# A change to a kernel

A Trainium2 kernel in Tile. Each change is traced through the code before it is run; then its result is given, and at the end why.

## The reference

~~~python
import numpy as np
import jax
import jax.numpy as jnp
def _softmax(x, axis=-1):
    return jax.nn.softmax(x, axis=axis)
def _gelu(x):
    return jax.nn.gelu(x, approximate=True)
def _silu(x):
    return jax.nn.silu(x)
def _sigmoid(x):
    return jax.nn.sigmoid(x)
def _layernorm(x, axis=-1, eps=1e-05):
    m = jnp.mean(x, axis=axis, keepdims=True)
    v = jnp.var(x, axis=axis, keepdims=True)
    return (x - m) / jnp.sqrt(v + eps)
def _scatter_add(tgt, idx, src, axis=0):
    return tgt.at[idx].add(src)
def _segment_sum(src, seg, n):
    return jax.ops.segment_sum(src, seg, n)
kernel_name = 'mk_gnn_ffn_d1_gnn_r8_ff7541'
def setup_inputs(seed: int=0):
    np.random.seed(seed)
    _w = jnp.asarray
    def _rec_inputs():
        import jax
        import jax.numpy as jnp
        _gk = jax.random.key(seed)
        x = -8.776e-05 + 1 * jax.random.normal(jax.random.fold_in(_gk, 1), (1250, 512), jnp.float32)
        _s = jax.random.randint(jax.random.fold_in(_gk, 2), (20000,), 0, 1250, jnp.int32)
        _d = jax.random.randint(jax.random.fold_in(_gk, 3), (20000,), 0, 1250, jnp.int32)
        _loop = jnp.arange(1250, dtype=jnp.int32)
        src = jnp.concatenate([_s, _d, _loop])
        dst = jnp.concatenate([_d, _s, _loop])
        _o = jnp.argsort(dst, stable=True)
        src = src[_o]
        dst = dst[_o]
        return (x, src, dst)
    x, src, dst = _rec_inputs()
    def _L0_gnn_setup():
        import jax, jax.numpy as jnp
        import numpy as np
        N, E, D = (1250, 20000, 512)
        def _graph_conv_max(x, src, dst, W_rel, b, W_root):
            agg = jax.ops.segment_max(x[src], dst, num_segments=N)
            agg = jnp.where(jnp.isfinite(agg), agg, 0.0)
            return agg @ W_rel.T + b + x @ W_root.T
        key = jax.random.key(seed)
        ks = jax.random.split(key, 8)
        x = jax.random.normal(ks[0], (N, D), dtype=jnp.float32)
        edge_index = jax.random.randint(ks[1], (2, E), 0, N, dtype=jnp.int64)
        s = 1.0 / np.sqrt(D)
        W1_rel = jax.random.uniform(ks[2], (D, D), jnp.float32, -s, s)
        b1 = jax.random.uniform(ks[3], (D,), jnp.float32, -s, s)
        W1_root = jax.random.uniform(ks[4], (D, D), jnp.float32, -s, s)
        W2_rel = jax.random.uniform(ks[5], (D, D), jnp.float32, -s, s)
        b2 = jax.random.uniform(ks[6], (D,), jnp.float32, -s, s)
        W2_root = jax.random.uniform(ks[7], (D, D), jnp.float32, -s, s)
        return {'x': x, 'edge_index': edge_index, 'W1_rel': W1_rel, 'b1': b1, 'W1_root': W1_root, 'W2_rel': W2_rel, 'b2': b2, 'W2_root': W2_root}
    _L0_gnn_all = _L0_gnn_setup()
    _L0_gnn_in = {k: v for k, v in _L0_gnn_all.items() if k in ('W1_rel', 'b1', 'W1_root', 'W2_rel', 'b2', 'W2_root')}
    del _L0_gnn_all
    def _L0_ffn_setup():
        import jax, jax.numpy as jnp
        import numpy as np
        B, T, D = (4, 1024, 512)
        E, F, CAP = (8, 256, 512)
        key = jax.random.key(seed)
        ks = jax.random.split(key, 6)
        s = 0.02
        return {'x': jax.random.normal(ks[0], (B, T, D), dtype=jnp.float32), 'Wr': jax.random.normal(ks[1], (D, E), dtype=jnp.float32) * s, 'W1': jax.random.normal(ks[2], (E, D, F), dtype=jnp.float32) * s, 'b1': jax.random.normal(ks[3], (E, F), dtype=jnp.float32) * s, 'W2': jax.random.normal(ks[4], (E, F, D), dtype=jnp.float32) * s, 'b2': jax.random.normal(ks[5], (E, D), dtype=jnp.float32) * s}
    _L0_ffn_all = _L0_ffn_setup()
    _L0_ffn_in = {k: v for k, v in _L0_ffn_all.items() if k in ('Wr', 'W1', 'b1', 'W2', 'b2')}
    del _L0_ffn_all
    return {'x': x, 'src': src, 'dst': dst, 'L0_gnn_W1_rel': _L0_gnn_in['W1_rel'], 'L0_gnn_b1': _L0_gnn_in['b1'], 'L0_gnn_W1_root': _L0_gnn_in['W1_root'], 'L0_gnn_W2_rel': _L0_gnn_in['W2_rel'], 'L0_gnn_b2': _L0_gnn_in['b2'], 'L0_gnn_W2_root': _L0_gnn_in['W2_root'], 'L0_ffn_Wr': _L0_ffn_in['Wr'], 'L0_ffn_W1': _L0_ffn_in['W1'], 'L0_ffn_b1': _L0_ffn_in['b1'], 'L0_ffn_W2': _L0_ffn_in['W2'], 'L0_ffn_b2': _L0_ffn_in['b2']}
def reference(x, src, dst, L0_gnn_W1_rel, L0_gnn_b1, L0_gnn_W1_root, L0_gnn_W2_rel, L0_gnn_b2, L0_gnn_W2_root, L0_ffn_Wr, L0_ffn_W1, L0_ffn_b1, L0_ffn_W2, L0_ffn_b2):
    import jax
    import jax.numpy as jnp
    def _L0_gnn_ref(x, edge_index, W1_rel, b1, W1_root, W2_rel, b2, W2_root):
        import jax, jax.numpy as jnp
        import numpy as np
        N, E, D = (1250, 20000, 512)
        def _graph_conv_max(x, src, dst, W_rel, b, W_root):
            agg = jax.ops.segment_max(x[src], dst, num_segments=N)
            agg = jnp.where(jnp.isfinite(agg), agg, 0.0)
            return agg @ W_rel.T + b + x @ W_root.T
        src, dst = (edge_index[0], edge_index[1])
        h = jax.nn.relu(_graph_conv_max(x, src, dst, W1_rel, b1, W1_root))
        h = jax.nn.relu(_graph_conv_max(h, src, dst, W2_rel, b2, W2_root))
        return h
    def _L0_ffn_ref(x, Wr, W1, b1, W2, b2):
        import jax, jax.numpy as jnp
        import numpy as np
        B, T, D = (4, 1024, 512)
        E, F, CAP = (8, 256, 512)
        Bb, Tt, Dd = x.shape
        N = Bb * Tt
        C = min(CAP, N)
        x_flat = x.reshape(N, Dd)
        logits = x_flat @ Wr
        probs = jax.nn.softmax(logits, axis=0)
        vals, idx = jax.lax.top_k(probs.T, C)
        selected = x_flat[idx]
        h = jax.nn.gelu(jnp.einsum('ecd,edf->ecf', selected, W1) + b1[:, None, :], approximate=False)
        out_e = jnp.einsum('ecf,efd->ecd', h, W2) + b2[:, None, :]
        weighted = vals[..., None] * out_e
        output = jnp.zeros_like(x_flat).at[idx.reshape(-1)].add(weighted.reshape(-1, Dd))
        return output.reshape(Bb, Tt, Dd)
    edge_index = jnp.stack([src, dst])
    x = x + _L0_gnn_ref(_layernorm(x, axis=-1), edge_index, L0_gnn_W1_rel, L0_gnn_b1, L0_gnn_W1_root, L0_gnn_W2_rel, L0_gnn_b2, L0_gnn_W2_root)
    x = x + _L0_ffn_ref(_layernorm(x, axis=-1)[None], L0_ffn_Wr, L0_ffn_W1, L0_ffn_b1, L0_ffn_W2, L0_ffn_b2)[0]
    return x
_drawn_inputs = setup_inputs
def setup_inputs(seed=0):
    import zlib
    import numpy as np
    out = dict(_drawn_inputs(seed))
    spreads = {}
    factors = {'L0_gnn_b1': 6.703,
     'L0_gnn_b2': 3.95,
     'L0_ffn_Wr': 8.0,
     'L0_ffn_W1': 8.0,
     'L0_ffn_b1': 64.0,
     'L0_ffn_W2': 8.0,
     'L0_ffn_b2': 64.0}
    for name, (base, spread) in spreads.items():
        noise = np.random.default_rng([zlib.crc32(name.encode()), seed]).standard_normal(out[name].shape)
        drawn = base * np.exp(spread * noise) if base else spread * noise
        out[name] = jnp.asarray(drawn.astype(out[name].dtype))
    for name, factor in factors.items():
        out[name] = (out[name] * factor).astype(out[name].dtype)
    return out
~~~

## The kernel

This version passes the check below. Parts that the changes do not touch are left out, as marked.

~~~python
from contextlib import ExitStack
import concourse.bass as bass
import concourse.tile as tile
from concourse import mybir
from concourse.bass import ds
from concourse.masks import make_identity
from concourse._compat import with_exitstack
F32 = mybir.dt.float32
I32 = mybir.dt.int32
BF16 = mybir.dt.bfloat16
AF = mybir.ActivationFunctionType
ALU = mybir.AluOpType
AX = mybir.AxisListType
PSUM = bass.MemoryType.PSUM
DRAM = bass.MemoryType.DRAM
P = 128
# ... lines 17 to 19 left out
    def __init__(self, tc, engine):
        self.tc, self.engine = tc, engine
# ... lines 22 to 28 left out
def fast_gnn(tc, ctx, sh, io, y_d):
# ... lines 30 to 32 left out
    TN, NT = sh["TN"], len(sh["rows"])
    N, D = x.shape
    KC = D // P
    LE = src.shape[1]
    NE = P * LE
    EPS = 1e-5
    BN, NB, BR = TN, NT, TN + 1
    C = NB * BR
    R = 2
    NR = NB * R
    K0 = 7
    LINES = 6
    TB = 3
    CAPS = (34, 15, 12, 11, 9, 8, 7, 5, 4, 2)
    W = 64
    NBIN = 40
    G = 4
    FRW = max(w for w in range(64, 200) if NE % w == 0)
    NF = NE // FRW
    dram = ctx.enter_context(tc.tile_pool(name="fdram", bufs=1, space=DRAM))
    keep = ctx.enter_context(tc.tile_pool(name="fkeep", bufs=1))
    dve, act, pe, pool, sp = (InOrder(tc, e) for e in (nc.vector, nc.scalar, nc.tensor, nc.gpsimd, nc.sync))
    key_d = dram.tile([1, NE + W], F32, name="key_d")
    table_d = [dram.tile([C + 2, D], F32, name=f"table{i}_d") for i in range(2)]
# ... lines 57 to 59 left out
    late_d = dram.tile([N, D], F32, name="ovf_d")
    acc = keep.tile([P, NT, D], F32, name="acc")
    ohs = keep.tile([P, NT, NR * TN], BF16, name="ohs")
    yT = ohs.rearrange("p t n -> p (t n)")[:, :2 * KC * N].bitcast(F32).rearrange("p (c n) -> p c n", c=KC)
    xh = keep.tile([P, NT, 3, D], BF16, name="xh")
    flag_i = keep.tile([1, 1], I32, name="flag_i")
    gctx = ctx.enter_context(ExitStack())
    gw = gctx.enter_context(tc.tile_pool(name="gw", bufs=1))
    gk = gctx.enter_context(tc.tile_pool(name="gwork", bufs=2))
    hp = gctx.enter_context(tc.tile_pool(name="hist", bufs=4))
    small = gctx.enter_context(tc.tile_pool(name="small", bufs=3))
    ps_t = gctx.enter_context(tc.tile_pool(name="ps_t", bufs=2, space=PSUM))
    ps_m = gctx.enter_context(tc.tile_pool(name="ps_m", bufs=2, space=PSUM))
    ps_q = gctx.enter_context(tc.tile_pool(name="ps_q", bufs=2, space=PSUM))
# ... lines 74 to 78 left out
    scratch = hp.tile([P, G * D], F32, name="hb")
# ... lines 80 to 86 left out
    for k, (t0, t1) in enumerate(((0, 3), (3, 6), (6, NT))):
# ... lines 88 to 92 left out
    taken = [0]
# ... lines 94 to 106 left out
    slot_i = gw.tile([P, NT], I32, name="slot_i")
    nat_i = gw.tile([P, NT, K0], I32, name="nat_i")
    for whole in (q_i, first_i, slot_i, nat_i):
# ... lines 110 to 123 left out
    after = borrowed(TN)
# ... lines 125 to 147 left out
    negrow = gk.tile([P, D], F32, name="line", bufs=LINES)[0:1, :]
    pool.memset(negrow, NEGT)
    zerorow = gk.tile([P, D], F32, name="line", bufs=LINES)[0:1, :]
    pool.memset(zerorow, 0.0)
    negh = gk.tile([P, D], F32, name="line", bufs=LINES)[0:1, :].bitcast(BF16)
# ... lines 153 to 155 left out
    for k in range(3):
        part = negh[:, :D] if k == 0 else negh[:, D:]
        sp.dma_start(xh[BN:BR, :, k, :], part.unsqueeze(1).to_broadcast([1, NT, D]))
    for tab in table_d:
        sp.dma_start(tab[:C, :].rearrange("(b r) d -> r b d", r=BR)[BN:BR],
                          negrow[:, :].unsqueeze(1).to_broadcast([1, NT, D]))
        sp.dma_start(tab[C:C + 1, :], negrow)
# ... lines 163 to 169 stand in the diff
        weights[layer][:2] = wroot, brow
    def load_rel(layer):
        wrel = gw.tile([P, KC, D], F32, name="wrel", bufs=1)
        sp.dma_start(wrel, io[f"w{layer + 1}_rel_t"].rearrange("(c p) n -> p c n", p=P))
        weights[layer][2] = wrel
    load_root(0)
    def stored(dest, rows):
        for p0, p1 in SPLIT:
            sp.dma_start(dest[p0:p1, :], rows[p0:p1])
    fr_f = gw.tile([1, NF], F32, name="fr_f")
    dve.tensor_copy(fr_f, fr_i)
    pfr = ps_m.tile([P, D], F32, name="pm")
# ... lines 182 to 194 left out
    found = hp.tile([P, G * D], F32, name="hb").bitcast(I32)[:, :NT * FRW].rearrange(
        "p (t j) -> p t j", j=FRW)
# ... lines 197 to 226 left out
    def parts(t, row, r1):
        act.copy(xh[:TN, t, 0, :], row)
        yield
        dve.tensor_sub(r1, row, xh[:TN, t, 0, :])
        act.copy(xh[:TN, t, 1, :], r1)
        yield
        dve.tensor_sub(xh[:TN, t, 2, :], r1, xh[:TN, t, 1, :])
        yield
    def parts_by_pe(t, row):
        act.copy(xh[:TN, t, 0, :], row)
        yield
        for k in (1, 2):
            pm = ps_m.tile([P, D], F32, name="pm")
# ... lines 240 to 244 left out
    def turned(rows, dest):
        pt = ps_t.tile([P, KC, P], F32, name="pt")
        for c in range(KC):
            pe.transpose(pt[:, c, :TN], rows[:, c * P:(c + 1) * P], ident[:TN, :TN])
        act.copy(dest, pt[:, :, :TN])
    rows_ahead = {}
    def fetch_row(layer, t):
        if t < NT:
            rows_ahead[t] = row = gk.tile([P, D], F32, name="ahead", bufs=4)
            sp.dma_start(row[:TN], table_d[layer][t * BR:t * BR + TN, :])
    ahead = {}
    def fetch_root(layer, t):
        if t < NT:
            ahead[t] = rl = gk.tile([P, D], F32, name="ahead", bufs=4)
            sp.dma_start(rl[:TN], root_d[layer][t * TN:(t + 1) * TN, :])
# ... lines 260 to 270 stand in the diff
        yield
        for c in range(KC):
            pe.matmul(pm[:TN], hT[:, c, :], wr[:, c, :], start=False, stop=(c == KC - 1))
            yield
        rt = gk.tile([P, D], F32, name="line", bufs=LINES)
        act.copy(rt[:TN], pm[:TN])
        sp.dma_start(root_d[layer][t * TN:(t + 1) * TN, :], rt[:TN])
# ... lines 278 to 299 left out
    first = gw.tile([P, NT], F32, name="first")
# ... lines 301 to 307 left out
    pnx = ps_m.tile([P, D], F32, name="pm")
# ... lines 309 to 315 left out
    over = gw.tile([P, NT], F32, name="over")
# ... lines 317 to 319 left out
    left = gw.tile([P, NT], F32, name="left")
# ... lines 321 to 326 left out
        cand = hp.tile([P, G * D], F32, name="hb")[:, :NB * TB * W].rearrange(
            "p (b t w) -> p b t w", t=TB, w=W)
# ... lines 329 to 351 left out
        for t, _ in lts:
# ... lines 353 to 372 left out
    def onehots(t):
        ob = ohs[:BR, t, :]
        dve.tensor_scalar(ob, ob, iota_p[:BR], None, op0=ALU.is_equal)
    def gathers(rows):
        hb = hp.tile([P, G * D], F32, name="hb").rearrange("p (g d) -> p g d", g=G)
        for k, (table, *idx) in enumerate(rows):
            table, idx = (table, idx[0]) if len(idx) == 1 else (table_d[table], late_i[idx[0]][:, idx[1]:idx[1] + 1])
            pool.indirect_dma_start(
                out=hb[:, k, :], out_offset=None, in_=table[:, :],
                in_offset=bass.IndirectOffsetOnAxis(ap=idx, axis=0))
        return hb, len(rows)
    def wide():
        return gk.tile([P, 2, D], F32, name="wide", bufs=2)
    def merged(hb_g, aw, fresh):
        hb, g = hb_g
        if g == 4 and fresh:
            dve.tensor_max(aw[:TN], hb[:TN, 0:2, :], hb[:TN, 2:4, :])
            return
        assert not fresh
        if g == 4:
            dve.tensor_max(hb[:TN, 0:2, :], hb[:TN, 0:2, :], hb[:TN, 2:4, :])
        if g == 3:
            dve.tensor_max(hb[:TN, 0, :], hb[:TN, 0, :], hb[:TN, 2, :])
        if g == 1:
            dve.tensor_max(aw[:TN, 0, :], aw[:TN, 0, :], hb[:TN, 0, :])
        else:
            dve.tensor_max(aw[:TN], aw[:TN], hb[:TN, 0:2, :])
    def folded(aw, into):
        dve.tensor_max(into, aw[:TN, 0, :], aw[:TN, 1, :])
    def grouped(rows):
        return [rows[j:j + G] for j in range(0, len(rows), G)]
    def own(layer, t):
# ... lines 405 to 411 stand in the diff
    def own_early(t):
        aw = wide()
        for k, hb_g in enumerate(early[t]):
            merged(hb_g, aw, k == 0)
        folded(aw, acc[:TN, t, :])
    def fetch_early(t):
        early.append([gathers(rows) for rows in grouped(own(0, t))])
    for t0 in range(0, NT, TB):
        listed(t0, min(t0 + TB, NT))
        for t in range(4 * (t0 // TB), min(4 * (t0 // TB) + 4, NT), 2):
# ... lines 422 to 437 left out
    ptot = ps_m.tile([P, D], F32, name="pm")
    pe.matmul(ptot[:TN, :NBIN], ones_b[:TN, :], cum[:TN, NT, :], start=True, stop=True)
    pos = ps_m.tile([P, D], F32, name="pm")
# ... lines 441 to 450 left out
    at = borrowed(NT, NBIN)
# ... lines 452 to 494 left out
    def block_steps(with_own):
        for t in range(NT):
            for b in range(NB):
                pq = ps_q.tile([P, R, D], F32, name="pq")
                for r in range(R):
                    oh = ohs[:BR, t, (b * R + r) * TN:(b * R + r + 1) * TN]
                    for k in range(3):
                        pe.matmul(pq[:TN, r, :], oh, xh[:BR, b, k, :], start=(k == 0), stop=(k == 2))
                yield
                if b == 0:
                    acc2 = gk.tile([P, R, D], F32, name="acc2", bufs=2)
                    act.copy(acc2[:TN], pq[:TN])
                else:
                    dve.tensor_max(acc2[:TN], acc2[:TN], pq[:TN])
                if b == NB - 1:
                    if t in with_own:
                        folded(acc2, acc2[:TN, 0, :])
                        dve.tensor_max(acc[:TN, t, :], acc[:TN, t, :], acc2[:TN, 0, :])
                    else:
# ... lines 514 to 542 stand in the diff
                    lists.add(k)
# ... lines 544 to 551 stand in the diff
                dve.tensor_max(aw[:TN, 0, :], hb_g[0][:TN, 0, :], hb_g[0][:TN, 1, :])
                assert len(rows) == 2
                whole(aw, False)
                continue
# ... lines 556 to 576 stand in the diff
            ao = aw[:, 0, :]
            if both:
                ao = gk.tile([P, D], F32, name="line", bufs=LINES)
                folded(aw, ao[:TN])
            stored(late_d[i * TN:(i + 1) * TN, :], ao)
        for i in range(NT):
            parts_ = [[(layer, i, k) for k in range(CAPS[i])][j:j + G] for j in range(0, CAPS[i], G)]
            for k, rows in enumerate(parts_):
                whole = (lambda aw, both, i=i: kept(aw, both, i)) if k + 1 == len(parts_) else None
                groups.append((rows, i, k == 0, whole))
        return groups
    def conv(layer, t, agT):
        pm = ps_m.tile([P, D], F32, name="pm")
        for c in range(KC):
# ... lines 591 to 609 stand in the diff
        inverted(t, t + 1)
        yn = gk.tile([P, D], F32, name="line", bufs=LINES)
        normed(t, yn[:TN])
        stored(y_d[t * TN:(t + 1) * TN, :], yn)
# ... lines 614 to 699 stand in the diff
def general_gnn(tc, ctx, sh, io, y_d):
    nc = tc.nc
    x, src, dst = io["x"], io["src"], io["dst"]
    ident, ones_row, ones_col = sh["ident"], sh["ones_row"], sh["ones_col"]
    TN, rows = sh["TN"], sh["rows"]
    NT = len(rows)
    N, D = x.shape
    KC = D // P
    NP = NT * P
    LE = src.shape[1]
    NE = P * LE
    EPS = 1e-5
    G = 4
    keep = ctx.enter_context(tc.tile_pool(name="keep", bufs=1))
    dram = ctx.enter_context(tc.tile_pool(name="dram", bufs=1, space=DRAM))
    xs = keep.tile([P, NT, D], F32, name="xs")
    yT = keep.tile([P, KC, N], F32, name="yT")
    gctx = ctx.enter_context(ExitStack())
    keep = gctx.enter_context(tc.tile_pool(name="wkeep", bufs=1))
# ... lines 719 to 743 left out
    with tc.tile_pool(name="srt", bufs=1) as sp, tc.tile_pool(name="srt2", bufs=2) as sp2, \
            tc.tile_pool(name="srt_ps", bufs=1, space=PSUM) as pp:
# ... lines 746 to 806 left out
            at = sp2.tile([P, NP], F32, name="at")
# ... lines 808 to 819 left out
    with tc.tile_pool(name="seg", bufs=1) as sp, tc.tile_pool(name="seg2", bufs=2) as sp2, \
            tc.tile_pool(name="seg_ps", bufs=2, space=PSUM) as pp:
# ... lines 822 to 839 left out
        first = sp.tile([P, P], F32, name="first")
# ... lines 841 to 867 left out
            row = sp2.tile([P, LE], F32, name="row")
# ... lines 869 to 878 left out
    ps_m = gctx.enter_context(tc.tile_pool(name="gps_m", bufs=3, space=PSUM))
# ... lines 880 to 896 left out
    with tc.tile_pool(name="ggw", bufs=1) as gw, tc.tile_pool(name="ggwork", bufs=2) as gk, \
            tc.tile_pool(name="ghist", bufs=7) as hp:
# ... lines 899 to 908 left out
        def root_part(layer, t):
            wroot, brow, _ = weights[layer]
            r = rows[t]
            pm = ps_m.tile([P, D], F32, name="pm")
            for c in range(KC):
                nc.tensor.matmul(pm[:r], yT[:, c, t * P:t * P + r], wroot[:, c, :],
                                 start=(c == 0), stop=False)
            nc.tensor.matmul(pm[:r], ones_row[:, :r], brow, start=False, stop=True)
            nc.scalar.copy(rootp[:r, t, :], pm[:r])
        def walk(layer, table):
            hd = hist_d[layer]
            prev = None
            for j0 in range(0, LE, G):
                g = min(G, LE - j0)
                hb = hp.tile([P, G, D], F32, name="hb")
# ... lines 924 to 956 left out
        def conv(layer, t):
            flat = hist_d[layer].rearrange("p j d -> (p j) d")
            r = rows[t]
            ag = gk.tile([P, D], F32, name="ag", bufs=3)
            nc.gpsimd.indirect_dma_start(
                out=ag[:, :], out_offset=None, in_=flat,
                in_offset=bass.IndirectOffsetOnAxis(ap=end_i[:, t:t + 1], axis=0))
            nc.vector.tensor_scalar_mul(ag, ag, has[:, t:t + 1])
            agT = gk.tile([P, KC, P], F32, name="agT")
            transposed(t, ag, agT[:, :, :r])
            pm = ps_m.tile([P, D], F32, name="pm")
            for c in range(KC):
                nc.tensor.matmul(pm[:r], agT[:, c, :r], weights[layer][2][:, c, :],
                                 start=(c == 0), stop=(c == KC - 1))
            hs = gk.tile([P, D], F32, name="hs", bufs=3)
            nc.vector.tensor_add(hs[:r], pm[:r], rootp[:r, t, :])
            return hs
# ... lines 974 to 992 left out
        for t in range(NT):
# ... lines 994 to 997 left out
            yn = gk.tile([P, D], F32, name="xn", bufs=3)
            normalized(t, yn)
            nc.sync.dma_start(y_d[t * P:t * P + r, :], yn[:r])
            transposed(t, yn, yT[:, :, t * P:t * P + r])
    gctx.close()
    return xs, yT
DENSE = 1
SHIFTS = (26, 22, 18, 14, 10, 6, 2, 0)
def pinned(tc):
# ... lines 1007 to 1013 stand in the diff
        self.KC, self.FC = KC, FC = D // P, F // P
        TN, rows = sh["TN"], sh["rows"]
        NT, N = len(rows), sum(rows)
        self.R = R = P // E
        CC = min(512, N) // P
        self.taken = 0
        def take(n, dtype=F32, of=spare):
            words = n if dtype in (F32, I32) else (n + 1) // 2
            part = of[:, self.taken:self.taken + words]
            self.taken += words
            return part if dtype == F32 else part.bitcast(dtype)[:, :n]
# ... lines 1025 to 1033 stand in the diff
        self.cand = take(8, I32)
        self.thr = take(CC)
        self.ccs = take(CC)
        self.lanes_b = take(P, BF16)
        self.low = take(P, BF16)
# ... lines 1039 to 1070 stand in the diff
        pool.affine_select(out=alike_v, in_=alike_v, compare_op=ALU.is_ge, fill=0.0, base=0,
                           pattern=[[-R, E], [0, R]], channel_multiplier=1)
        pool.affine_select(out=alike_v, in_=alike_v, compare_op=ALU.is_ge, fill=0.0, base=R - 1,
                           pattern=[[R, E], [0, R]], channel_multiplier=-1)
        pool.memset(self.mask, 1.0)
        pool.affine_select(out=self.mask, in_=self.mask, compare_op=ALU.is_equal, fill=0.0, base=0,
                           pattern=[[-R, E]], channel_multiplier=1)
        pool.memset(self.ones, 1.0)
        pool.memset(self.low, 1.0)
        pool.affine_select(out=self.low, in_=self.low, compare_op=ALU.is_ge, fill=0.0, base=0,
                           pattern=[[1, P]], channel_multiplier=-1)
        CC = self.thr.shape[1]
# ... lines 1083 to 1089 left out
        pool.iota(self.pay.rearrange("p (t e) k -> p t e k", e=E)[:, :, :, 1], pattern=[[1, NT], [0, E]],
                  base=0, channel_multiplier=0, allow_small_or_imprecise_dtypes=True)
        dve.tensor_single_scalar(self.cand[:, 7:8], self.lane_i, 3, op=ALU.bitwise_and)
        dve.tensor_single_scalar(self.lane_i, self.lane_i, R - 1, op=ALU.bitwise_and)
        for i, shift in enumerate(SHIFTS[:-1]):
            dve.tensor_single_scalar(self.cand[:, i:i + 1], self.lane_i, shift, op=ALU.logical_shift_left)
    def logits(self, t, pl):
        dve, act, pe, pool, sp = self.engines
        r, TN, KC = self.sh["rows"][t], self.sh["TN"], self.KC
        E = self.sh["fw1"].shape[0]
        if not self.rep_made:
            self.rep_made = True
            for c in range(KC):
                act.copy(self.wr_rep[:, c], self.wr_s[:, c].unsqueeze(2).to_broadcast([P, E, self.R]))
# ... lines 1104 to 1109 stand in the diff
        k = e * self.FC + f
        self.engines[1].activation(self.hT[:, f, c0:c0 + w], ph[:, :w], AF.Gelu, bias=self.fb1_s[:, k:k + 1])
    def dense_steps(self):
        dve, act, pe, pool, sp = self.engines
        TN, rows, KC, FC = self.sh["TN"], self.sh["rows"], self.KC, self.FC
        NT = len(rows)
        cuts = [0, 4, 7, NT]
        for e in range(DENSE):
# ... lines 1118 to 1128 stand in the diff
                        if k == 1:
                            yield
                    if early:
                        self.waiting.append((e, f, c0, w, ph))
                    else:
                        self.hidden(e, f, c0, w, ph)
                    yield
            for t in range(NT):
                r = rows[t]
                po = self.bank()
                self.bias(po[:r], e, r)
                for f in range(FC):
                    pe.matmul(po[:r], self.hT[:, f, t * TN:t * TN + r], w2[:, f, :],
                              start=False, stop=(f == FC - 1))
                act.copy(self.res[e][:r, t, :], po[:r])
                yield
    def softmax(self):
        dve, act, pe, pool, sp = self.engines
        sm = self.sm
        dve.reduce_max(sm[:, 0:1], self.tops, axis=AX.X)
        dve.tensor_scalar_mul(sm[:, 1:2], sm[:, 0:1], -1.0)
        dve.memset(sm[:, 2:3], 0.0)
# ... lines 1151 to 1162 stand in the diff
            next(self.steps, None)
def expert_choice(tc, ctx, sh, xs, yT, y_d, out, head):
    nc = tc.nc
    dve, act, pe, pool, sp = pinned(tc)
    ident, rows, TN = sh["ident"], sh["rows"], sh["TN"]
    fw1, fw2 = sh["fw1"], sh["fw2"]
    E, D, F = fw1.shape
    N = out.shape[0]
    KC = D // P
    FC = F // P
    NT = len(rows)
    CAP = min(512, N)
    CC = CAP // P
    R = P // E
    NE = NT * E
    alike, cand, prob, pay = head.alike, head.cand, head.prob, head.pay
    beside = head.beside
    rp = ctx.enter_context(tc.tile_pool(name="route", bufs=1))
    rp2 = ctx.enter_context(tc.tile_pool(name="route2", bufs=2))
    fwp = ctx.enter_context(tc.tile_pool(name="fwp", bufs=3))
    ps_t = ctx.enter_context(tc.tile_pool(name="fps_t", bufs=2, space=PSUM))
    ps_m = ctx.enter_context(tc.tile_pool(name="fps_m", bufs=4, space=PSUM))
# ... lines 1185 to 1199 left out
    head.bias = bias
    head.bank = lambda: ps_m.tile([P, D], F32, name="pm")
    weights = {}
    def fetch(e):
        if e < E:
            w1 = fwp.tile([P, KC, F], F32, name="w1")
            sp.dma_start(w1, fw1[e].rearrange("(c p) f -> p c f", p=P))
            w2 = fwp.tile([P, FC, D], F32, name="w2")
            sp.dma_start(w2, fw2[e].rearrange("(c p) d -> p c d", p=P))
            weights[e] = (w1, w2)
# ... lines 1210 to 1217 left out
    base = rp.tile([P, 1], I32, name="base")
# ... lines 1219 to 1223 left out
    left = rp.tile([P, NT, E], F32, name="left_e")
    jk = rp.tile([P, N], F32, name="jk")
    bound = cand[:, 0:1]
    late = []
    for i, shift in enumerate(SHIFTS):
        cnt = rp2.tile([P, 1], F32, name="cnt")
        dve.tensor_scalar(jk, prob, bound.bitcast(F32), None, op0=ALU.is_ge,
                          op1=ALU.add, accum_out=cnt)
        sat = rp2.tile([P, 1], F32, name="sat")
# ... lines 1233 to 1245 stand in the diff
        if shift:
            ahead = rp2.tile([P, 1], I32, name="ahead_b")
            dve.tensor_tensor(ahead, base, cand[:, i + 1:i + 2], op=ALU.bitwise_or)
        unit = float(1 << shift)
        step_i = rp2.tile([P, 1], I32, name="step_i")
        dve.tensor_scalar(step_i, pn, unit if shift else 4.0 / R, -unit, op0=ALU.mult, op1=ALU.add)
        if shift:
            bound = rp2.tile([P, 1], I32, name="bound")
            dve.tensor_tensor(bound, ahead, step_i, op=ALU.bitwise_or)
            dve.tensor_tensor(base, base, step_i, op=ALU.bitwise_or)
        def add(step_i=step_i, h=halves[:, (0 if shift >= 14 else 1):(1 if shift >= 14 else 2)]):
            dve.scalar_tensor_tensor(h, step_i, 1.0, h, op0=ALU.mult, op1=ALU.add)
# ... lines 1258 to 1279 left out
        pr = ps_m.tile([P, D], F32, name="pm")
# ... lines 1281 to 1291 left out
    pt_ = ps_m.tile([P, D], F32, name="pm")
# ... lines 1293 to 1305 left out
    at = rp.tile([P, NT, E], F32, name="at")
# ... lines 1307 to 1309 left out
    over = rp.tile([P, NE, CC - 1], F32, name="over")
# ... lines 1311 to 1313 left out
    dve.reduce_sum(acol, over, axis=AX.X)
# ... lines 1315 to 1321 left out
    def listed(e):
# ... lines 1323 to 1332 left out
        got = rp2.tile([P, CC, 5], F32, name="got")
# ... lines 1334 to 1357 left out
    def expert(e, idx, val, ysel):
        w1, w2 = weights.pop(e)
# ... lines 1360 to 1366 left out
        hT = rp2.tile([P, FC, CAP], F32, name="hT")
        for f in range(FC):
            ph = ps_m.tile([P, D], F32, name="pm")
# ... lines 1370 to 1376 left out
            po = ps_m.tile([P, D], F32, name="pm")
# ... lines 1378 to 1393 left out
    made = listed(DENSE)
# ... lines 1395 to 1398 left out
    for e in range(DENSE, E):
# ... lines 1400 to 1406 left out
        if e + 1 < E:
            made = listed(e + 1)
# ... lines 1409 to 1429 left out
):
    nc = tc.nc
    N, D = x.shape
# ... lines 1433 to 1435 left out
    dram = ctx.enter_context(tc.tile_pool(name="ydram", bufs=1, space=DRAM))
# ... lines 1437 to 1443 left out
    sh = {"ident": ident, "ones_row": ones_row, "ones_col": ones_col,
          "wr": wr, "fw1": fw1, "fb1_t": fb1_t, "fw2": fw2, "fb2": fb2}
    TN = 125
    assert N % TN == 0
    fast = dict(TN=TN, rows=[TN] * (N // TN))
    wide = dict(TN=P, rows=[min(P, N - t * P) for t in range((N + P - 1) // P)])
    flags = const.tile([1, 1], I32, name="flags")
    with ExitStack() as st:
        xs, yT, flag_i, head = fast_gnn(tc, st, {**sh, **fast}, io, y_d[0])
        nc.vector.tensor_copy(flags, flag_i)
        expert_choice(tc, st, {**sh, **fast}, xs, yT, y_d[0], out, head)
    n_again = nc.values_load(flags[0:1, 0:1], min_val=0, max_val=1)
    with tc.For_i(0, n_again, 1):
        with ExitStack() as st:
# ... lines 1458 to 1470 stand in the diff
    import numpy as np
    import concourse.bacc as bacc
    from concourse.bass_utils import run_bass_kernel_spmd as run
    a = {k: np.asarray(v) for k, v in inputs.items()}
    n, d = a["x"].shape
    n_edges = a["src"].shape[0]
# ... lines 1477 to 1483 left out
    given = {
# ... lines 1485 to 1501 left out
    for name, v in given.items():
        v = np.ascontiguousarray(v)
        arrays[f"in_{name}"] = v
        args.append(nc.dram_tensor(f"in_{name}", v.shape, mybir.dt.from_np(v.dtype), kind="ExternalInput").ap())
    args.append(nc.dram_tensor("out_0", (n, d), F32, kind="ExternalOutput").ap())
# ... lines 1507 to 1510 left out
~~~

## The check

Each version is built for the chip and then run in the instruction-level simulator with its race detector on. The run must end, and the outputs must be finite and agree with the reference within bounds. A version can fail by a data race, a semaphore race, a deadlock, NaN or inf, wrong values, a read of memory that it has not written, or a refusal by the build. The simulator fills memory that was never written with NaN and refuses most reads of bytes that still belong to an earlier tile. Tile gives a tile its slot at its first write; tiles of one tag take their slots in the order in which the code first writes them, while other ready work may be reordered; a deadlock over slots is found when the kernel is built. The race detector takes semaphore waits and drains, with what follows from them, as order. Queue order serves between TensorE's matmuls and transposes, except in the row-tile case below; on another engine it does not order a compute instruction's write after an earlier compute instruction's read, whatever the distance. It also counts as data races, when nothing orders them, two engines on one PSUM bank and 32-partition quadrant, reads included; two matmuls from different row tiles of one tiling mode into one bank and quadrant; and two Pool instructions in which different Q7 cores both read or both write the same 16 partitions, the cores being counted from each operand's start partition. A wait on an engine's compute instruction covers its earlier compute instructions. Most reads of SBUF or PSUM bytes last written under another tensor's name are refused, padding included.

## Change 1, to the kernel above

~~~diff
--- before.py
+++ after.py
@@ -163,7 +163,7 @@
         sp.dma_start(tab[C + 1:C + 2, :], zerorow)
     weights = [[None] * 3, [None] * 3]
     def load_root(layer):
-        wroot = gw.tile([P, KC, D], F32, name="wroot", bufs=1)
+        wroot = keep.tile([P, KC, D], F32, name="wroot")
         sp.dma_start(wroot, io[f"w{layer + 1}_root_t"].rearrange("(c p) n -> p c n", p=P))
         brow = gw.tile([1, D], F32, name="brow", bufs=1)
         sp.dma_start(brow, io[f"b{layer + 1}"])
@@ -260,11 +260,11 @@
     def root_part(layer, t):
         wr, br, _ = weights[layer]
         hT = gk.tile([P, KC, TN], F32, name="turn", bufs=3)
-        turned(rows_ahead.pop(t)[:TN], hT)
-        if t + 3 < NT:
+        turned(rows_ahead.pop(t)[:TN] if layer == 0 else acc[:TN, t, :], hT)
+        if layer == 0 and t + 3 < NT:
             fetch_row(layer, t + 3)
-        else:
-            fetch_root(layer, t + 3 - NT)
+        elif t + 3 >= NT:
+            fetch_root(layer, order[layer][t + 3 - NT])
         yield
         pm = ps_m.tile([P, D], F32, name="pm")
         pe.matmul(pm[:TN], ones_row[:, :TN], br, start=True, stop=False)
@@ -405,7 +405,6 @@
         return [(table_d[layer], nat_i[:, t, k:k + 1]) for k in range(K0)]
     def back(t):
         return [(late_d, slot_i[:, t:t + 1])]
-    EARLY = 4
     KEPT = 3
     early = []
     begin_rows(half, NT)
@@ -514,29 +513,37 @@
                         folded(acc2, acc[:TN, t, :])
                 yield
     ROOT_PIECES = 2 + KC
+    LEAD = 6
     BEFORE = 4
     def in_turn(pieces):
         for piece in pieces:
             yield from piece
-    def first_phase(layer, lead, groups, lists, blocks, done):
-        roots = in_turn([root_part(layer, t) for t in range(NT)])
-        n_steps, given = NT * NB, 0
-        def step():
-            nonlocal done, given
-            if layer == 0 and done % NB == 4 and done // NB + 2 < NT:
-                onehots(done // NB + 2)
-            if layer == 0 and done == NB + 2:
+    class Blocks:
+        def __init__(self, layer, with_own, during):
+            self.layer, self.during = layer, during
+            self.steps = block_steps(with_own)
+            self.roots = in_turn([root_part(layer, t) for t in range(NT)])
+            self.done = self.given = self.base = 0
+        def step(self, roots=True):
+            if self.layer == 0 and self.done % NB == 4 and self.done // NB + 2 < NT:
+                onehots(self.done // NB + 2)
+            if self.layer == 0 and self.done == NB + 2:
                 own_early(2)
-            next(blocks)
-            done += 1
-            while given < done * ROOT_PIECES * NT // n_steps:
-                next(roots, None)
-                given += 1
-            next(blocks)
-        while done < lead:
-            step()
+            next(self.steps)
+            self.done += 1
+            while roots and self.given < (self.done - self.base) * ROOT_PIECES * NT // (self.during - self.base):
+                next(self.roots, None)
+                self.given += 1
+            next(self.steps)
+        def over(self):
+            return self.done == NT * NB
+    def first_part(layer, blocks, lists):
+        groups = late_groups(layer)
+        lead = blocks.done + BEFORE
+        if layer:
+            blocks.base = blocks.done
         for n, (rows, i, fresh, whole) in enumerate(groups):
-            due = lead + BEFORE + (n_steps - lead - BEFORE) * n // len(groups)
+            due = lead + (blocks.during - lead) * n // len(groups)
             for k in range(NT):
                 if len(lists) < min(n + 3, NT) and k not in lists:
                     late_list(k)
@@ -544,8 +551,8 @@
             if 2 * n > len(groups) and weights[layer][2] is None:
                 load_rel(layer)
             hb_g = gathers(rows)
-            while done < due:
-                step()
+            while blocks.done < due:
+                blocks.step()
             if fresh:
                 aw = wide()
             if len(rows) < 4 and fresh:
@@ -556,21 +563,13 @@
             merged(hb_g, aw, fresh)
             if whole:
                 whole(aw, True)
-        while done < n_steps:
-            step()
-        for _ in roots:
+        while blocks.done < blocks.during:
+            blocks.step()
+        for _ in blocks.roots:
             pass
     def joined(aw, t):
         folded(aw, aw[:TN, 0, :])
         dve.tensor_max(acc[:TN, t, :], acc[:TN, t, :], aw[:TN, 0, :])
-    def own_groups(layer, tiles):
-        groups = []
-        for t in tiles:
-            parts_ = grouped(own(layer, t))
-            for k, rows in enumerate(parts_):
-                whole = (lambda aw, both, t=t: joined(aw, t)) if k + 1 == len(parts_) else None
-                groups.append((rows, None, k == 0, whole))
-        return groups
     def late_groups(layer):
         groups = []
         def kept(aw, both, i):
@@ -591,19 +590,16 @@
             pe.matmul(pm[:TN], agT[:, c, :], weights[layer][2][:, c, :], start=(c == 0), stop=False)
         pe.matmul(pm[:TN], ident[:TN, :TN], ahead.pop(t)[:TN], start=False, stop=True)
         return pm
+    ready = set()
     def hidden(t, pm):
-        row = gk.tile([P, D], F32, name="line", bufs=LINES)
-        act.activation(row[:TN], pm[:TN], AF.Relu)
-        stored(table_d[1][t * BR:t * BR + BN, :], row)
-        fetch_root(0, t + 3)
-        r1 = gk.tile([P, D], F32, name="line", bufs=LINES)
-        yield from parts(t, row[:TN], r1[:TN])
+        act.activation(acc[:TN, t, :], pm[:TN], AF.Relu)
+        stored(table_d[1][t * BR:t * BR + BN, :], acc[:, t, :])
+        ready.add(t)
+        yield
     def residual(t, pm):
-        xt = x_tiles[t % 6]
-        fetch_root(1, t + 3)
-        fetch_x(t + 3)
-        yield
+        xt = x_tiles[order[1].index(t) % 3]
         dve.scalar_tensor_tensor(acc[:TN, t, :], pm[:TN], 0.0, xt[:TN], op0=ALU.max, op1=ALU.add)
+        fetch_x(order[1].index(t) + 3)
         moments(t)
         spread(t, t + 1)
         yield
@@ -614,86 +610,113 @@
         yield
         turned(yn[:TN], yT[:, :, t * TN:(t + 1) * TN])
         yield
+        while second.done < 7 * NB:
+            yield
         head.logits(t, ps_t.tile([P, KC, P], F32, name="pt").rearrange("p c n -> p (c n)"))
         yield
-    def second_phase(layer, finish, beside):
-        going, turns = [], {}
-        def on():
+    def last_part(layer, blocks, starts, finish, at, beside):
+        fetched, going = {}, []
+        def fetch(k):
+            if k >= NT:
+                return
+            t = order[layer][k]
+            if layer == 0 and t < KEPT:
+                if t == 0:
+                    hb_g = gathers([(late_d, slot_i[:, j:j + 1]) for j in range(KEPT)])
+                    for j in range(KEPT):
+                        fetched[j] = hb_g
+            else:
+                fetched[t] = [gathers(rows) for rows in grouped(own(layer, t) + back(t))]
+        def tile_work(k):
+            t = order[layer][k]
+            got = fetched.pop(t)
+            if layer == 0 and t < KEPT:
+                dve.tensor_max(acc[:TN, t, :], acc[:TN, t, :], got[0][:TN, t, :])
+            else:
+                aw = wide()
+                merged(got[0], aw, True)
+                yield
+                merged(got[1], aw, False)
+                while blocks.done < (t + 1) * NB:
+                    yield
+                joined(aw, t)
+            yield
+            if not blocks.over():
+                yield
+            hT = gk.tile([P, KC, TN], F32, name="turn", bufs=3)
+            turned(acc[:TN, t, :], hT)
+            yield
+            pm = conv(layer, t, hT)
+            if k + 3 < NT:
+                fetch_root(layer, order[layer][k + 3])
+            yield
+            yield from finish(t, pm)
+        fetch(0)
+        begun = tick = 0
+        while begun < NT or going:
+            if not blocks.over():
+                blocks.step(roots=False)
+            else:
+                beside()
+            if tick in at:
+                at[tick]()
+            if begun < NT and tick >= starts[begun]:
+                fetch(begun + 1)
+                going.append(tile_work(begun))
+                begun += 1
             for g in list(going):
                 if next(g, True):
                     going.remove(g)
-        def own_rest(t):
-            aw = wide()
-            for k, rows in enumerate(grouped(own(layer, t))):
-                merged(gathers(rows), aw, k == 0)
-            joined(aw, t)
-        def backs(tiles):
-            hb, _ = gathers([(late_d, slot_i[:, t:t + 1]) for t in tiles])
-            for k, t in enumerate(tiles):
-                dve.tensor_max(acc[:TN, t, :], acc[:TN, t, :], hb[:TN, k, :])
-        def turn(t):
-            turns[t] = gk.tile([P, KC, TN], F32, name="turn", bufs=3)
-            turned(acc[:TN, t, :], turns[t])
-        def ended(*tiles):
-            for t in tiles:
-                if t not in turns:
-                    turn(t)
-                if t + 1 in ready:
-                    turn(t + 1)
-                g = finish(t, conv(layer, t, turns.pop(t)))
-                next(g)
-                on()
-                going.append(g)
-        own_rest(4)
-        backs((0, 1, 2, 3))
-        ready = (0, 1, 2, 3)
-        own_rest(5)
-        ended(0, 1)
-        own_rest(6)
-        ended(2, 3)
-        backs((4, 5, 6, 7))
-        ready = (4, 5, 6, 7)
-        own_rest(7)
-        ended(4, 5)
-        own_rest(8)
-        ended(6, 7)
-        own_rest(9)
-        beside()
-        backs((8, 9))
-        ready = (8, 9)
-        if layer == 1:
-            head.constants()
-            head.begin(4)
-        ended(8, 9)
-        while going:
-            on()
-            if layer == 1:
-                head.begin(1)
-    first_phase(0, 6, late_groups(0) + own_groups(0, range(KEPT, EARLY)), set(),
-                block_steps(set(range(KEPT))), 0)
+            tick += 1
+    order = {0: (3, 0, 1, 2, 4, 5, 6, 7, 8, 9), 1: tuple(range(NT))}
+    first = Blocks(0, set(range(KEPT)), 50)
+    for _ in range(LEAD):
+        first.step()
+    first_part(0, first, set())
     pbad = ps_m.tile([P, D], F32, name="pm")
     pe.matmul(pbad[:1, :1], bads, ones_col, start=True, stop=True)
     dve.tensor_scalar(flag_i, pbad[:1, :1], 1.0, None, op0=ALU.min)
-    ready_steps = 5
-    blocks = block_steps(set())
+    second = None
+    splits, whole = {}, set()
+    def next_layer():
+        nonlocal second
+        if second is None:
+            second = Blocks(1, set(), 55)
+        for t, g in splits.items():
+            if next(g, True):
+                whole.add(t)
+        t = len(splits)
+        if t < NT and t in ready:
+            r1 = gk.tile([P, D], F32, name="line", bufs=LINES)
+            splits[t] = parts(t, acc[:TN, t, :], r1[:TN])
+            next(splits[t])
+        if second.done < NB - 1 and second.done in whole:
+            second.step(roots=False)
+    last_part(0, first, (0, 4, 7, 10, 14, 20, 26, 32, 38, 43), hidden, {5: lambda: load_root(1)}, next_layer)
+    while len(whole) < NT:
+        next_layer()
+    first_part(1, second, set(range(NT)))
+    words = ohs.rearrange("p t n -> p (t n)").bitcast(F32)[:, KC * N:]
+    x_tiles = [words[:, k * D:(k + 1) * D] for k in range(3)]
+    def fetch_x(k):
+        if k < NT:
+            t = order[1][k]
+            sp.dma_start(x_tiles[k % 3][:TN], x[t * TN:(t + 1) * TN, :])
+    spare_w = keep.tile([P, KC, D], F32, name="wroot").rearrange("p c d -> p (c d)")
+    head = Routing(tc, sh, words[:, 3 * D:], xh.rearrange("p t k d -> p (t k d)").bitcast(F32), spare_w, yT)
+    def wide_q():
+        pq = ps_q.tile([P, R, D], F32, name="pq")
+        return pq[:, 0, :], pq[:, 1, :]
+    head.wide = [wide_q, wide_q, lambda: [ps_m.tile([P, D], F32, name="pm") for f in range(2)]]
     def begun():
-        load_root(1)
-        for _ in range(2 * ready_steps):
-            next(blocks)
-    second_phase(0, hidden, begun)
-    for t in range(3):
-        fetch_row(1, t)
-    first_phase(1, 10, late_groups(1) + own_groups(1, range(EARLY)), set(range(NT)), blocks, ready_steps)
-    head = Routing(tc, sh, ohs.rearrange("p t n -> p (t n)").bitcast(F32)[:, KC * N:],
-                   xh.rearrange("p t k d -> p (t k d)").bitcast(F32), yT)
-    head.wide = lambda: ps_q.tile([P, R, D], F32, name="pq")
-    x_tiles = [head.left[:, k * D:(k + 1) * D] for k in range(6)]
-    def fetch_x(t):
-        if t < NT:
-            sp.dma_start(x_tiles[t % 6][:TN], x[t * TN:(t + 1) * TN, :])
-    for t in range(3):
-        fetch_x(t)
-    second_phase(1, residual, lambda: None)
+        head.load()
+        for k in range(3):
+            fetch_x(k)
+    def dense():
+        if not head.made:
+            head.constants()
+        head.begin(1)
+    last_part(1, second, (0, 4, 9, 13, 17, 22, 26, 30, 35, 39), residual, {0: head.load_dense, 5: begun}, dense)
     head.softmax()
     gctx.close()
     return acc, yT, flag_i, head
@@ -1007,7 +1030,7 @@
     nc = tc.nc
     return [InOrder(tc, e) for e in (nc.vector, nc.scalar, nc.tensor, nc.gpsimd, nc.sync)]
 class Routing:
-    def __init__(self, tc, sh, spare, spare2, yT):
+    def __init__(self, tc, sh, spare, spare2, spare_w, yT):
         self.tc, self.sh, self.yT = tc, sh, yT
         self.engines = dve, act, pe, pool, sp = pinned(tc)
         E, D, F = sh["fw1"].shape
@@ -1025,9 +1048,9 @@
         self.take = take
         self.wr_s = take(KC * E).rearrange("p (c e) -> p c e", c=KC)
         self.wr_rep = take(KC * P).rearrange("p (c e r) -> p c e r", c=KC, r=R)
-        self.prob = take(N)
         self.tops = take(NT)
         self.sm = take(4)
+        self.prob = take(N)
         self.alike = take(P)
         self.mask = take(E)
         self.lane_i = take(1, I32)
@@ -1039,32 +1062,37 @@
         self.ones = take(P, BF16)
         self.pay = take(NT * E * 5, BF16).rearrange("p (n k) -> p n k", k=5)
         self.fb1_s = take(E * FC)
-        self.dense = [(take(KC * F).rearrange("p (c f) -> p c f", c=KC),
-                       take(FC * D).rearrange("p (c d) -> p c d", c=FC)) for e in range(DENSE)]
-        self.left = spare[:, self.taken:]
+        self.taken = 0
+        self.dense = [(take(KC * F, of=spare_w).rearrange("p (c f) -> p c f", c=KC),
+                       take(FC * D, of=spare_w).rearrange("p (c d) -> p c d", c=FC)) for e in range(DENSE)]
         self.taken = 0
         self.hT = take(FC * N, of=spare2).rearrange("p (c n) -> p c n", c=FC)
         self.res = [take(NT * D, of=spare2).rearrange("p (t d) -> p t d", d=D) for e in range(DENSE)]
         self.rep_made = False
         self.waiting = []
+        self.have = set()
         self.steps = self.dense_steps()
-        sp.dma_start(self.wr_s, sh["wr"].rearrange("(c p) e -> p c e", p=P))
+        self.made = False
+    def load(self):
+        self.engines[4].dma_start(self.wr_s, self.sh["wr"].rearrange("(c p) e -> p c e", p=P))
+    def load_dense(self):
+        sp = self.engines[4]
+        for e, (w1, w2) in enumerate(self.dense):
+            sp.dma_start(w1, self.sh["fw1"][e].rearrange("(c p) f -> p c f", p=P))
+            sp.dma_start(w2, self.sh["fw2"][e].rearrange("(c p) d -> p c d", p=P))
     @staticmethod
     def words(sh):
         E, D, F = sh["fw1"].shape
         NT, N = len(sh["rows"]), sum(sh["rows"])
         KC, FC, CC = D // P, F // P, min(512, N) // P
-        return (KC * E + KC * P + N + NT + 4 + P + E + 9 + 2 * CC + 3 * P // 2 + NT * E * 5 // 2 + E * FC
-                + DENSE * (KC * F + FC * D)), FC * N + DENSE * NT * D
+        return (KC * E + KC * P + N + NT + 4 + P + E + 9 + 2 * CC + 3 * P // 2 + NT * E * 5 // 2 + E * FC,
+                FC * N + DENSE * NT * D, DENSE * (KC * F + FC * D))
     def constants(self):
         dve, act, pe, pool, sp = self.engines
-        fw1, fw2 = self.sh["fw1"], self.sh["fw2"]
-        E, R = fw1.shape[0], self.R
+        E, R = self.sh["fw1"].shape[0], self.R
         NT = len(self.sh["rows"])
         sp.dma_start(self.fb1_s, self.sh["fb1_t"])
-        for e, (w1, w2) in enumerate(self.dense):
-            sp.dma_start(w1, fw1[e].rearrange("(c p) f -> p c f", p=P))
-            sp.dma_start(w2, fw2[e].rearrange("(c p) d -> p c d", p=P))
+        self.made = True
         pool.iota(self.lane_i, pattern=[[0, 1]], base=0, channel_multiplier=1)
         pool.memset(self.alike, 1.0)
         alike_v = self.alike.rearrange("p (e r) -> p e r", r=R)
@@ -1104,6 +1132,7 @@
         for c in range(KC):
             pe.matmul(pl[:, :r], self.wr_rep[:, c].rearrange("p e r -> p (e r)"),
                       self.yT[:, c, t * TN:t * TN + r], start=(c == 0), stop=(c == KC - 1))
+        self.have.add(t)
         act.copy(self.prob[:, t * TN:t * TN + r], pl[:, :r])
         dve.reduce_max(self.tops[:, t:t + 1], self.prob[:, t * TN:t * TN + r], axis=AX.X)
     def hidden(self, e, f, c0, w, ph):
@@ -1118,11 +1147,13 @@
             w1, w2 = self.dense[e]
             for n, (t0, t1) in enumerate(zip(cuts, cuts[1:])):
                 c0, w = t0 * TN, sum(rows[t0:t1])
-                early = e == 0 and n < 2
+                early = e == 0
+                while early and any(t not in self.have for t in range(t0, t1)):
+                    yield
                 if early:
-                    both = self.wide()
+                    both = self.wide[n]()
                 for f in range(FC):
-                    ph = both[:, f, :] if early else self.bank()
+                    ph = both[f] if early else self.bank()
                     for k in range(KC):
                         pe.matmul(ph[:, :w], w1[:, k, f * P:(f + 1) * P], self.yT[:, k, c0:c0 + w],
                                   start=(k == 0), stop=(k == KC - 1))
@@ -1151,12 +1182,13 @@
         act.activation(self.prob, self.prob, AF.Exp, bias=sm[:, 1:2], accum_out=sm[:, 2:3])
         dve.reciprocal(sm[:, 3:4], sm[:, 2:3])
         dve.tensor_scalar_mul(self.prob, self.prob, sm[:, 3:4])
-        self.begin(8)
+        while len(self.waiting) < self.FC * 3:
+            next(self.steps)
         for job in self.waiting:
             self.hidden(*job)
     def begin(self, n):
         for _ in range(n):
-            if len(self.waiting) < 2 * self.FC:
+            if len(self.waiting) < self.FC * 3:
                 next(self.steps)
     def beside(self, n=1):
         for _ in range(n):
@@ -1233,13 +1265,13 @@
         dve.tensor_single_scalar(sat, cnt, CAP - 0.5, op=ALU.is_gt)
         pn = ps_x.tile([P, 1], F32, name="pn")
         pe.matmul(pn, alike, sat, start=True, stop=True)
-        if i == 0:
-            for t in range(NT):
+        if i in (1, 2):
+            for t in range(NT // 2) if i == 1 else range(NT // 2, NT):
                 r = rows[t]
                 pt = ps_t.tile([P, KC, P], F32, name="pt")
                 pe.transpose(pt[:r, 0, :], prob[:, t * TN:t * TN + r], ident)
                 act.copy(pcol[:r, t, :], pt[:r, 0, :].rearrange("p (e r) -> p e r", r=R)[:, :, 0])
-        else:
+        elif i:
             beside()
         for job in late:
             job()
@@ -1458,13 +1490,15 @@
             xs, yT = general_gnn(tc, st, {**sh, **wide}, io, y_d[1])
             both = {**sh, **wide}
             spool = st.enter_context(tc.tile_pool(name="spare", bufs=1))
-            first, second = (spool.tile([P, n], F32, name=f"spare{k}") for k, n in enumerate(Routing.words(both)))
-            head = Routing(tc, both, first, second, yT)
+            parts = [spool.tile([P, n], F32, name=f"spare{k}") for k, n in enumerate(Routing.words(both))]
+            head = Routing(tc, both, *parts, yT)
+            head.load()
+            head.load_dense()
             head.constants()
             with tc.tile_pool(name="lps", bufs=2, space=PSUM) as lps:
                 for t in range(len(both["rows"])):
                     head.logits(t, lps.tile([P, D], F32, name="pl"))
-                head.wide = lambda: lps.tile([P, 2, D], F32, name="pw")
+                head.wide = [lambda: [lps.tile([P, D], F32, name=f"pw{f}", bufs=3) for f in range(2)]] * 3
                 head.softmax()
             expert_choice(tc, st, both, xs, yT, y_d[1], out, head)
 def kernel(**inputs):
~~~

### Trace

1. Hunks in order.
 - `load_root`: `wroot` moves from `gw` to `keep`, same tag, one buffer.
 - `root_part`: layer 1 takes `acc[:TN, t, :]` instead of a fetched row; `fetch_root` follows `order`.
 - `EARLY` goes.
 - `Blocks`, `first_part` and `last_part` replace the phase functions; `own_groups` goes.
 - `hidden` writes `acc`; `residual` uses three `x_tiles`.
 - Logits wait for `second.done` to reach 70.
 - The driver defers `parts` to `next_layer`.
 - `Routing`: third spare buffer, `prob` moved, `load`/`load_dense` split out, `have` and `made` added, all three dense chunks early, `wide` a list.
 - `expert_choice`: `pcol` transposes split over i = 1, 2.
 - Fallback: three spares, `pw0`/`pw1` with 3 buffers.

2. `wroot` slot. Three tiles share one slot: layer 0, layer 1, `spare_w`. `load_root(1)` runs at tick 5 of the first `last_part`, after `for _ in blocks.roots` has drained layer 0. `load_dense` at tick 0 of the second `last_part` follows the layer 1 drain. `dense` takes 4*256 + 2*512 = 2048 words of KC*D = 2048. It fits exactly, and `keep` outlives `gctx`. The GNN phase has the same total. `expert_choice` has 8 KiB more held in `keep`, after `gw` and its siblings close; that phase's total cannot be formed.

3. Does layer 1 overwrite `acc[t]` before its root reads it? `next_layer` stops at `second.done < NB - 1`, so base is at most 9. Tile 0's fold happens in the step making done 10. Its root quota is (10-9)*60//46 = 1, so one `next(self.roots)` emits `turned(acc[:TN, 0, :])`. Only then does the second `next(self.steps)` fold into `acc`. A smaller base gives no less than one piece. For tile 1, done 20 gives 11*60//46 = 14 pieces, while its turn is piece 6 (five yields per root). Tile 4 at done 50 gives 53, needing 21. Tile 5 folds at 60, after roots end. The tightest case is in order by one line.

4. Are the bf16 parts complete before layer 1 reads them? `next_layer` runs only when `first` is over, or after `last_part`. A step for block b needs `second.done in whole`, and `whole.add(t)` follows exhaustion of `parts`. Tile 9 enters `ready` at about tick 52. `while len(whole) < NT` finishes all ten before `first_part(1, ...)`, so no fold can precede a `parts` read of `acc`. `table_d[1]` stores also precede the folds in code.

5. Layer 0 `last_part`: done is 51 + tick. `order[0]` begins 3, 0, 1, 2. Tile 3 merges at ticks 0 and 1 and convolves at 4; its own rows plus back make 8 rows, two groups of four, matching `got[0]` and `got[1]`. Tiles 0 to 2 start at 4, 7, 10 and share one gather, filled by `fetch(1)` at tick 0. Tile 8 starts at 38, needs 90, met at 39. Tile 9 starts at 43 and holds until tick 49, when done is 100. The root fetches from t = 7, 8, 9 are for 3, 0, 1, and each conv at k fetches `order[k + 3]`; at most three "ahead" tiles are pending of four.

6. `hb` slots, four. Tile 3 has two, the shared gather one. At tick 10 `fetch(4)` takes the fourth and one of tile 3's. At tick 14 `fetch(5)` needs the other and the shared tile, last read by tile 2 at tick 10. Later starts are at least 4 ticks apart and `got[1]` is read one tick after a start. Every prior occupant's last reader is earlier in code. `wide` has two slots; tile 8's aw ends before tile 9's starts. No cycle.

7. The overlay on `ohs`. A row is 12500 words, 1250 per tile. `yT` covers words 0 to 5000, tiles 0 to 3. `x_tiles` cover 5000 to 6536, tiles 4 and 5. Then `wr_s` and `wr_rep` end at 7080, `tops` and `sm` at 7094, all in tile 5. `prob` runs 7094 to 8344, into tile 6. The rest ends at 6536 + 2369 = 8905, in tile 7.
 Layer 1 has done 56 + tick, so `begun` at tick 5 sees 61: tiles 0 to 5 are read. Logits wait for 70, covering `prob`. `constants` is reached only by `beside()`, once blocks are over. Each overwrite follows its readers; moving `tops` and `sm` ahead of `prob` does no harm.

8. Is `xt` loaded before `residual` reads it? Tile 0: ticks 0, 1, a pass at 2, turn at 3, conv at 4, finish at 5. `if tick in at` runs before the `going` loop, so `begun` comes first. `fetch_x` of index + 3 follows the `scalar_tensor_tensor` reading that slot. `wr_s` is loaded at tick 5, logits start no earlier than 14.

9. PSUM. `wide_q` is called twice and takes both `ps_q` slots; it is reached only when blocks are over. The third `wide` takes both `ps_m` slots and holds them to `softmax`. It requires tiles 7, 8, 9 in `have`, after their conv; chunks 0 and 1 required the others. The printed `softmax` lines before `self.hidden` allocate no PSUM. `begin` stops at six waiting jobs, `softmax` steps until six, then activates all, before `gctx.close()`. `hT` overlays `xh` only there, after the last block; 7620 words fit in 7680.

10. Remaining dense work. Before, 14 steps were left after four jobs, and the search gave seven. Now ten are left and the search gives five, at i = 3 to 7. After the loop five are needed instead of seven, so the unseen later calls still suffice. `pcol` is filled by i = 2 from an unchanged `prob`; `jk` takes the compare output. Its readers are in lines left out.

11. Fallback: "pl" takes two banks, `pw0` and `pw1` three each, 8 in all. Chunk widths 512, 384 and 354 fit a bank. The three spares keep the former total, and `load`, `load_dense` and `constants` precede use.

12. Names. `first` was a tile and is rebound to `Blocks`; a closure in omitted lines, such as `late_list`, could read it. `EARLY` and `head.left` could likewise be used there. Those lines are left out, and no printed line shows such a use.

13. Weighing: no fault found. The riskiest access is the layer 1 fold into `acc[0]`, closed by the single root piece emitted between the two `next(self.steps)`. Next is `prob` over tile 6, closed by `while second.done < 7 * NB`. The residual risk is in omitted lines and the later phase's space. The forecast is a pass.

Verdict before the run: it passes the check (chance of passing: 82 in 100).

### Result

The version passed the check.

## Why change 1 passed

A near version gave wrong values:

~~~text
output 0 (1250, 512): relative error 1.034e-01 (under 2e-2 is asked for); farthest at (94, 107): -10.273164749145508 for -5.568239688873291
~~~

From that version to this one:

~~~diff
--- before.py
+++ after.py
@@ -691,5 +691,5 @@
             splits[t] = parts(t, acc[:TN, t, :], r1[:TN])
             next(splits[t])
-        if second.done < NB and second.done in whole:
+        if second.done < NB - 1 and second.done in whole:
             second.step(roots=False)
     last_part(0, first, (0, 4, 7, 10, 14, 20, 26, 32, 38, 43), hidden, {5: lambda: load_root(1)}, next_layer)
~~~

The easiest place to break was layer 1's root product for tile 0. It now reads `acc[:TN, 0, :]`, the same rows that `folded(acc2, acc[:TN, t, :])` overwrites with the neighbour maximum at block 9. Both are correctly synchronised, so only code order decides which value the root reads.

`next_layer` steps with `roots=False`. The bound `second.done < NB - 1` leaves `base` at 9 at most. The step that makes `done` 10 then emits (10-9)*60//46 = 1 root piece, `turned(acc[:TN, 0, :], hT)`, before its second `next(self.steps)` folds.

The near version had `second.done < NB`. Tile t's split starts in call t (from 0) and completes in call t+3, so call 12 adds tile 9 to `whole`, finds `done` at 9 and steps. Tile 0's fold is emitted with no root piece, and its root product later takes the aggregate instead of the hidden rows.

The message fits: finite wrong values, relative error 1.034e-01, farthest at row 94, inside tile 0's rows 0 to 124. It names no instruction, so the link rests on the one differing line. The deciding rule, that a value must be read in code order before its overwrite, comes from the code.

On a chip. No chip run of this version is shown, and a pass in the simulator leaves that open.

The trace in hindsight. The forecast was right. Step 3 decided it: base at most 9 and one piece before the fold; its 14 and 53 recount correctly. Its "five yields per root" is false: `root_part` yields after the turn, after the bias matmul and four times in the `KC` loop, six in all, as `ROOT_PIECES = 2 + KC` says. So tile 1's turn is piece 7, not 6, and tile 4's is piece 25, not 21; 14 and 53 still cover them.

Step 9 is false where it says the `softmax` lines before `self.hidden` "allocate no PSUM". `next(self.steps)` can reach `self.wide[n]()`. By recount, beside runs at ticks 45 to 51, seven steps against eight for two chunks, so `softmax` itself takes the two `ps_m` tiles. That is harmless, since every conv is over.

Steps 2, 10 and 12 rested partly on left-out lines: later-phase space, remaining `beside` calls and `pcol` readers, and the rebound `first`. The pass settles those for the simulated run. The fallback of step 11 is built; that it executed is not shown.

To carry over. When a generator-driven schedule reads a buffer in place of a saved copy, count by hand the last step allowed ahead and check that the read is emitted before the step that overwrites the buffer.
